# A change to a kernel

A Trainium2 kernel in raw Bass. Each change is traced through the code before it is run; then its result is given, and at the end why.

## The inputs

From the reference program:

~~~python
kernel_name = 'mk_adaln_ffn_d2_seqx_r8_e47c89'
~~~

The reference program's inputs, by name, type and shape:

~~~text
x: float32 [32, 32, 256]
itok_B_0_7: int32 [32]
fside_8xS_0: float32 [8, 32]
L0_cond_weights: float32 [8, 32, 32]
L0_ffn_gate_w: float32 [32, 256]
L0_ffn_w11: float32 [32, 128, 256]
L0_ffn_w33: float32 [32, 128, 256]
L0_ffn_w22: float32 [32, 256, 128]
L0_ffn_sw1: float32 [256, 256]
L0_ffn_sw2: float32 [256, 256]
L0_ffn_sw3: float32 [256, 256]
L1_cond_weights: float32 [8, 32, 32]
L1_ffn_w_up: float32 [512, 256]
L1_ffn_w_down: float32 [256, 512]
~~~

## The kernel

This version passes the check below. Parts that the changes do not touch are left out, as marked.

~~~python
from contextlib import ExitStack
import numpy as np
import concourse.bass as bass
from concourse import mybir
P = 128
B, S, D = 32, 32, 256
N = B * S
NT = N // P
NPAIR = NT // 2
BPT = P // S
KD = D // P
SUBJ = 8
E, INTER = 32, 128
GROUPS, TOPK_G, TOPK = 8, 4, 6
ROUTE_SCALE = 2.5
SHARED = 2
EA = E + SHARED
WCOLS = KD * 2 * INTER + D
TILES_MAX = N * TOPK // P + E - 1
TILES = -(-TILES_MAX // 8) * 8
UNROLL = 8
YR = 4
YG_EARLY = 2
ROW = D + E
STEPS = TILES // 2
ROUNDS = STEPS // UNROLL
LAST_TILES = TILES_MAX - 2 * (STEPS - 1)
HOT = 4
UP = 512
KU = UP // P
QMAX = 127.0
EPS = 1e-5
MAGIC = 12582912.0
# ... lines 34 to 37 left out
ALU = mybir.AluOpType
ACT = mybir.ActivationFunctionType
AX = mybir.AxisListType
C_ID = 0
C_HAD = C_ID + P
C_LOWER = C_HAD + 3 * P
C_IOTA = C_LOWER + P
C_DIAG = C_IOTA + P
C_TOKEN = C_DIAG + BPT
C_END = C_TOKEN + NT
def build(nc, x, subj_rows, bias, gate, experts, cond, w_up, w_down, consts, out, xf_dram, y_dram):
    ctx = ExitStack()
    with ctx:
        def sb(name, shape, dt=F32):
            return ctx.enter_context(nc.sbuf_tensor(name, shape, dt))
        def sem(name):
            return ctx.enter_context(nc.semaphore(name))
        ps = ctx.enter_context(nc.psum_tensor("ps", [P, 8, 512], F32))
        X = sb("X", [P, NT, D])
        cst = sb("cst", [P, C_END])
        ident, had, lower = (cst[:, c:c + P] for c in (C_ID, C_HAD, C_LOWER))
        had_rows = [cst[:, C_HAD + a * P:C_HAD + (a + 2) * P] for a in range(KD)]
# ... lines 60 to 67 left out
        magic = sb("magic", [P, 1])
# ... lines 69 to 78 left out
        cond_bd = sb("cond_bd", [P, 2, NT, P])
# ... lines 80 to 112 left out
        W = sb("W", [P, EA, WCOLS])
        wflat = W[:, :, :].rearrange("p e c -> p (e c)")
        NR = UP
        r, r2, r3, r4 = ([wflat[:, n * NR:(n + 1) * NR].rearrange("p (m n) -> p m n", m=KU) for n in (2 * m, 2 * m + 1)]
                         for m in range(4))
        yg_late = wflat[:, 8 * NR:8 * NR + (NT - YG_EARLY) * TOPK * D].rearrange("p (i k d) -> p i k d", i=NT - YG_EARLY, k=TOPK)
        def yg(i, k):
            if i >= YG_EARLY:
                return yg_late[:, i - YG_EARLY, k, :]
            area, at = (xT_area, rows_area)[(i * TOPK + k) // NT], (i * TOPK + k) % NT
            return area[:, at * D:(at + 1) * D]
        L1_AT = 8 * NR + (NT - YG_EARLY) * TOPK * D
        q1t = wflat[:, L1_AT:L1_AT + NT * D].rearrange("p (i d) -> p i d", i=NT)
        xcT = wflat[:, L1_AT + NT * D:L1_AT + 2 * NT * D].rearrange("p (a n) -> p a n", a=KD)
        sg = sb("sg", [P, 2, 2, INTER])
        h = sb("h", [P, 2, 2, P])
        xg_area = sb("xg_area", [P, UNROLL * 2 * ROW])
        xg = xg_area[:, :].rearrange("p (u t d) -> p u t d", u=UNROLL, t=2)
        xgT_area = sb("xgT_area", [P, 2 * 512])
        xgT = xgT_area[:, :].rearrange("p (u t k n) -> p u t k n", u=2, t=2, k=KD)
        q1T = xgT_area[:, :].bitcast(BF16).rearrange("p (k n) -> p k n", k=KD)
        y_area = sb("y_area", [P, YR * 2 * D])
        yv = y_area[:, :].rearrange("p (u c) -> p u c", u=YR)
        hot_row = y_area[:, 0:HOT * TOPK * P // 2].bitcast(F16).rearrange("p (r c k) -> p r c k", r=HOT, k=TOPK)
        HT = HOT * TOPK * TILES // 2
        hot_tile, token_tile = (xg_area[:, n * HT:(n + 1) * HT].bitcast(F16).rearrange("p (r c k) -> p r c k", r=HOT, k=TOPK)
                                for n in range(2))
        up_s, down_s = xT_area[:, 0:1024], xT_area[:, 1024:2048]
        w_abs = sb("w_abs", [P, 2])
        w_tot = sb("w_tot", [P, 2])
        w_inv = sb("w_inv", [P, 2])
        w_up_scaled = sb("w_up_scaled", [P, 1])
        wt_area = sb("wt_area", [P, 2048])
        w_now = wt_area[:, :].rearrange("p (u t c) -> p u t c", u=2, t=2)
        w_t = rows_area[:, :].rearrange("p (n c) -> p n c", n=2)
        q2T = wt_area[:, 0:512].bitcast(BF16).rearrange("p (t a n) -> p t a n", t=2, a=KU)
        wc_area = sb("wc_area", [P, 1024])
        w_c = wc_area[:, :].bitcast(BF16).rearrange("p (n c) -> p n c", n=2)
        q2t = wc_area[:, :].rearrange("p (t c) -> p t c", t=2)
        tern = sb("tern", [P, 2, KD * UP], BF16)
        amax1, m1, qs1, f1, fsq, guard2, amax2, m2, qs2, f2 = (
            sb(n, [P, NT]) for n in "amax1 m1 qs1 f1 fsq guard2 amax2 m2 qs2 f2".split())
        def named(names):
            return [sem(name) for name in names.split()]
        cst_in, small_in, x_in, gate_in, wq_in, sw_in, w_in, xf_out, out_done = named(
            "cst_in small_in x_in gate_in wq_in sw_in w_in xf_out out_done")
        xg_in = named(" ".join(f"xg_in{u}" for u in range(UNROLL)))
        y_out = named(" ".join(f"y_out{u}" for u in range(YR)))
        yg_in = [named(" ".join(f"yg_in{i}_{k}" for k in range(TOPK))) for i in range(NT)]
        sums_psum, x_ready = named("sums_psum x_ready")
        filled, cond_ready, rows_psum, rows_ready, xT_psum, xT_ready, logits_psum, scores_ready = named(
            "filled cond_ready rows_psum rows_ready xT_psum xT_ready logits_psum scores_ready")
        w_abs_ready, w_tot_psum, w_inv_ready, w_t_ready, tern_ready = named("w_abs_ready w_tot_psum w_inv_ready w_t_ready tern_ready")
        sgu, ssg, sh, sy = named("sh_gu_ready sh_sg_ready sh_h_ready sh_y_done")
        base_ready, chosen_ready, rank_psum, place_ready, tile_e_ready, tile_e_psum, expert_ready, tile8_ready, token_tile_ready, hot_ready, hot_used, slots_ready = named(
            "base_ready chosen_ready rank_psum place_ready tile_e_ready tile_e_psum expert_ready tile8_ready token_tile_ready hot_ready hot_used slots_ready")
        xa_psum, xgT_ready, gu_ready, sg_ready, h_ready, w_now_ready, y_psum, y_copied = named(
            "xa_psum xgT_ready gu_ready sg_ready h_ready w_now_ready y_psum y_copied")
        fetch_ready, xc_psum, xcT_ready, hd_psum = named("fetch_ready xc_psum xcT_ready hd_psum")
        qs1_ready, q1t_ready, q1_ready, q1T_psum, q1T_ready = named("qs1_ready q1t_ready q1_ready q1T_psum q1T_ready")
        up_psum, r_ready, r2_ready, mixed_ready, f_psum = named("up_psum r_ready r2_ready mixed_ready f_psum")
        qs2_ready, q2t_ready, q2_ready, q2T_psum, q2T_ready, d_psum, final_ready = named(
            "qs2_ready q2t_ready q2_ready q2T_psum q2T_ready d_psum final_ready")
        zeroed, blank, cw_ready, cw_out, mark_ready = named("zeroed blank cw_ready cw_out mark_ready")
        dve_chain = sem("dve_chain")
        block = ctx.enter_context(nc.Block())
        SH = SHARED * NPAIR
        WCHUNK = 4
        W_FIRST = 2 * WCHUNK
        flat2 = "p t c -> p (t c)"
        def tiles_in(u, last):
            return LAST_TILES if last and u == UNROLL - 1 else 2
        @block.sync
        def _(sp):
            sp.dma_start(cst[:, :], consts).then_inc(cst_in, 16)
            sp.dma_start(subj[:, :], subj_rows).then_inc(small_in, 16)
            sp.dma_start(bias_s[:, :], bias).then_inc(small_in, 16)
            sp.dma_start(cond_w[:, :, :, :], cond).then_inc(small_in, 16)
            sp.dma_start(X[:, :, :], x).then_inc(x_in, 16)
            sp.dma_start(gate_s[:, :, :], gate).then_inc(gate_in, 16)
            sp.dma_start(W[:, E:EA, :], experts[E:EA].rearrange("e p c -> p e c")).then_inc(sw_in, 16)
            def load_experts(e):
                sp.dma_start(W[:, e:e + WCHUNK, :], experts[e:e + WCHUNK].rearrange("e p c -> p e c")).then_inc(w_in, 16)
# ... lines 196 to 222 left out
            for i in range(NT):
                sp.wait_ge(final_ready, i + 1)
                sp.dma_start(out[i], X[:, i, :]).then_inc(out_done, 16)
            sp.wait_ge(out_done, 16 * NT)
        @block.gpsimd
        def _(pool):
# ... lines 229 to 236 left out
            nc.gpsimd.tensor_copy(lowerb[:, :], lower)
            nc.gpsimd.tensor_copy(iota_k[:, :, :], iota.unsqueeze(2).broadcast_to([P, P, TOPK])).then_inc(filled, 1)
            def gather(s):
                for t in range(tiles_in(s % UNROLL, s == STEPS - 1)):
                    nc.gpsimd.indirect_dma_start(xg[:, s % UNROLL, t, :], None, xf_dram,
                                                 bass.IndirectOffsetOnAxis(slot_token[:, 2 * s + t:2 * s + t + 1], 0)
                                                 ).then_inc(xg_in[s % UNROLL], 16)
# ... lines 244 to 256 left out
            for i in range(NT):
                if i == YG_EARLY:
                    pool.wait_ge(y_copied, STEPS)
                for k in range(TOPK):
                    nc.gpsimd.indirect_dma_start(yg(i, k), None, y_dram,
                                                 bass.IndirectOffsetOnAxis(fetch[:, i, k:k + 1], 0)).then_inc(yg_in[i][k], 16)
        def experts_of(engine, s0, steps):
            _, es = nc.values_load_multi_w_load_instructions(
                expert_of[0:1, bass.ds(s0 * 2, 2 * steps)], engines=[engine], min_val=0, max_val=E - 1,
                skip_runtime_bounds_check_because="the row counts experts that end and is capped at E - 1")
            return es
        def halfbank(b):
            return ps[:, b, :].rearrange("p (t c) -> p t c", t=2)
        @block.tensor
        def _(pe):
            T = nc.tensor
            pe.wait_ge(x_in, 16)
            for i in range(NT):
                pe.wait_ge(cond_ready, i // 2 + 1)
                T.matmul(halfbank(i // 2)[:, i % 2, :], cond_bd[:, 0, i, :], X[:, i, :], start=True, stop=True).then_inc(rows_psum, 1)
            pe.wait_ge(filled, 1)
            for q in range(NPAIR):
# ... lines 279 to 281 left out
                for t in range(2):
                    for k in range(KD):
                        at = k * 256 + t * P
                        mm = T.transpose(ps[:, 4 + q % 2, at:at + P], rows[:, 2 * q + t, k * P:(k + 1) * P], ident)
                mm.then_inc(xT_psum, 1)
            pe.wait_ge(gate_in, 16)
            for i in range(NT):
                pe.wait_ge(xT_ready, i // 2 + 1)
                for k in range(KD):
                    mm = T.matmul(ps[:, 7, i * E:(i + 1) * E], xT[:, k, i * P:(i + 1) * P], gate_s[:, k, :],
                                  start=(k == 0), stop=(k == KD - 1))
            mm.then_inc(logits_psum, 1)
            def sh_gate_up(s):
                e, q = E + s // NPAIR, s % NPAIR
                for c in range(2):
                    for k in range(KD):
                        at = k * 256 + c * INTER
                        mm = T.matmul(halfbank(4 + s % 2)[:, c, :], W[:, e, at:at + INTER], xT[:, k, q * 256:(q + 1) * 256],
                                      start=(k == 0), stop=(k == KD - 1))
                mm.then_inc(sgu, 1)
            def sh_down(s):
                e, q = E + s // NPAIR, s % NPAIR
                if e == E:
                    T.matmul(ps[:, q, :], ident, X[:, 2 * q:2 * q + 2, :].rearrange(flat2),
                             start=True, stop=False, skip_group_check=True)
                pe.wait_ge(sh, s + 1)
                for t in range(2):
                    mm = T.matmul(halfbank(q)[:, t, :], h[:, s % 2, t, :], W[:, e, 512:512 + D],
                                  start=False, stop=(e == EA - 1), skip_group_check=True)
                mm.then_inc(sy, 1)
            def ranks():
                pe.wait_ge(chosen_ready, 1)
                T.matmul(ps[:, 7, 256:512], lowerb[:, :], chosen[:, :, :].rearrange("p i e -> p (i e)"), start=True, stop=False)
                for j in range(NT - 1):
                    mm = T.matmul(ps[:, 7, 256 + (j + 1) * E:512].rearrange("p (i e) -> p i e", e=E), onesb[:, :],
                                  chosen[:, j, :].unsqueeze(1).broadcast_to([P, NT - 1 - j, E]),
                                  start=False, stop=(j == NT - 2))
                for j in range(NT):
                    mm = T.matmul(ps[:, 7, 0:E], onesb[:, :], chosen[:, j, :], start=(j == 0), stop=(j == NT - 1))
                mm.then_inc(rank_psum, 1)
            def tile_experts():
                pe.wait_ge(tile_e_ready, 1)
                pe.wait_ge(place_ready, 1)
                T.matmul(ps[0:1, 7, 64:64 + TILES], tile_e[:, :], ident[:, 0:TILES], start=True, stop=True).then_inc(tile_e_psum, 1)
            def invert(i):
                pe.wait_ge(token_tile_ready, i + 1)
                pe.wait_ge(expert_ready, 1)
                for k in range(TOPK):
                    mm = T.matmul(ps[:, 7, 160:160 + TILES], hot_row[:, i % HOT, :, k], token_tile[:, i % HOT, :, k],
                                  start=(i == 0 and k == 0), stop=(i == NT - 1 and k == TOPK - 1))
                mm.then_inc(hot_used, 1)
# ... lines 333 to 355 left out
            def turn_in(s0, u, n=2):
                pe.wait_ge(xg_in[u % UNROLL], s0 * (32 // UNROLL) + 32 * (u // UNROLL) + 16 * n)
                for t in range(n):
                    for k in range(KD):
                        at = (2 * t + k) * P
                        mm = T.transpose(ps[:, u % 2, at:at + P], xg[:, u % UNROLL, t, k * P:(k + 1) * P], ident)
                mm.then_inc(xa_psum, 1)
            def gate_up(s0, u, n=2):
                pe.wait_ge(w_now_ready, s0 + (u + 1))
                pe.wait_ge(xgT_ready, s0 + (u + 1))
                for t in range(n):
                    for c in range(2):
                        for k in range(KD):
                            at = k * 256 + c * INTER
                            mm = T.matmul(halfbank(2 + u % 2)[:, t, c * P:(c + 1) * P], w_now[:, u % 2, t, at:at + INTER],
                                          xgT[:, u % 2, t, k, :], start=(k == 0), stop=(k == KD - 1))
                mm.then_inc(gu_ready, 1)
            def down(es, s0, u, n=2, first=False):
                pe.wait_ge(h_ready, s0 + (u + 1))
                if not first:
                    pe.wait_ge(y_copied, s0 + (u - 1))
                for t, e in enumerate(es[2 * u:2 * u + n]):
                    mm = T.matmul(halfbank(6 + u % 2)[:, t, :], h[:, u % 2, t, :],
                                  W[:, bass.ds(e, 1), 512:512 + D], start=True, stop=True)
                mm.then_inc(y_psum, 1)
            def round_(s0, first=False, last=False):
                es = experts_of(mybir.EngineType.PE, s0, UNROLL)
                for u in range(UNROLL):
                    if not last or u + 2 < UNROLL:
                        turn_in(s0, u + 2, tiles_in(u + 2, last))
                    if not last or u + 1 < UNROLL:
                        gate_up(s0, u + 1, tiles_in(u + 1, last))
                    down(es, s0, u, tiles_in(u, last), first and u < 2)
# ... lines 389 to 393 left out
            pe.wait_ge(base_ready, NPAIR)
            gate_up(0, 0)
            round_(0, first=True)
            pe.wait_ge(w_abs_ready, 1)
            T.matmul(ps[:, 5, 0:2], ones[:, :], w_abs[:, :], start=True, stop=True).then_inc(w_tot_psum, 1)
            with pe.Fori(1, ROUNDS - 1) as it:
                round_(it * UNROLL)
            round_(STEPS - UNROLL, last=True)
            def sums(i):
                if i >= 1:
                    pe.wait_ge(x_ready, i)
                for k in range(TOPK):
                    pe.wait_ge(yg_in[i][k], 16)
                    mm = T.matmul(ps[:, 6, 0:D], ident, yg(i, k), start=(k == 0), stop=(k == TOPK - 1))
                mm.then_inc(sums_psum, 1)
            def condition1(i):
                pe.wait_ge(x_ready, i + 1)
                if i == 0:
                    pe.wait_ge(cond_ready, NPAIR + NPAIR)
                else:
                    pe.wait_ge(xcT_ready, i)
                for a in range(KD):
                    mm = T.matmul(ps[:, 0, a * P:(a + 1) * P], X[:, i, a * P:(a + 1) * P], cond_bd[:, 1, i, :],
                                  start=True, stop=True)
                mm.then_inc(xc_psum, 1)
            def hadamard1(i):
                pe.wait_ge(xcT_ready, i + 1)
                if i >= 1:
                    pe.wait_ge(q1T_ready, i)
                for a in range(KD):
                    mm = T.matmul(ps[:, 1, 0:D], xcT[:, a, i * P:(i + 1) * P], had_rows[a], start=(a == 0), stop=(a == KD - 1))
                mm.then_inc(hd_psum, 1)
            def turn1(i):
                pe.wait_ge(q1_ready, i + 1)
                for k in range(KD):
                    mm = T.transpose(ps[:, 1, k * P:(k + 1) * P], q1t[:, i, k * P:(k + 1) * P], ident)
                mm.then_inc(q1T_psum, 1)
            def up(i):
                pe.wait_ge(q1T_ready, i + 1)
                if i == 0:
                    pe.wait_ge(tern_ready, 1)
                if i >= 2:
                    pe.wait_ge(r_ready, i - 1)
                for m in range(KU):
                    for k in range(KD):
                        mm = T.matmul(ps[:, 2 + i % 2, m * P:(m + 1) * P], tern[:, 0, k * UP + m * P:k * UP + (m + 1) * P],
                                      q1T[:, k, i * P:(i + 1) * P], start=(k == 0), stop=(k == KD - 1))
                mm.then_inc(up_psum, 1)
            def hadamard2(i):
                pe.wait_ge(mixed_ready, i + 1)
                if i >= 2:
                    pe.wait_ge(q2T_ready, i - 1)
                for a in range(KU):
                    mm = T.matmul(ps[:, 4 + i % 2, a * P:(a + 1) * P], r4[i % 2][:, a, :], had, start=True, stop=True)
                mm.then_inc(f_psum, 1)
            def turn2(i):
                pe.wait_ge(q2_ready, i + 1)
                for a in range(KU):
                    mm = T.transpose(ps[:, 4 + i % 2, a * P:(a + 1) * P], q2t[:, i % 2, a * P:(a + 1) * P], ident)
                mm.then_inc(q2T_psum, 1)
            def down2(i):
                pe.wait_ge(q2T_ready, i + 1)
                if i >= 1:
                    pe.wait_ge(final_ready, i)
                for a in range(KU):
                    mm = T.matmul(ps[:, 7, 0:D], q2T[:, i % 2, a, :], tern[:, 1, a * D:(a + 1) * D],
                                  start=(a == 0), stop=(a == KU - 1))
                mm.then_inc(d_psum, 1)
            pe.wait_ge(y_copied, STEPS)
            for j in range(NT + 4):
                for step, lag in ((sums, 0), (down2, 4), (turn1, 1), (hadamard2, 2), (condition1, 0), (up, 1), (hadamard1, 0), (turn2, 3)):
                    if 0 <= j - lag < NT:
                        step(j - lag)
        @block.scalar
        def _(act):
            A = nc.scalar
            for i in range(NT):
                act.wait_ge(rows_psum, i // 2 * 2 + 2)
                A.activation(rows[:, i, :], halfbank(i // 2)[:, i % 2, :], ACT.Identity, bias=bias_row[:, i:i + 1]
                             ).then_inc(rows_ready, 1)
            act.wait_ge(logits_psum, 1)
            A.activation(scores[:, :, :].rearrange("p i e -> p (i e)"), ps[:, 7, 0:NT * E], ACT.Sigmoid).then_inc(scores_ready, 1)
            def sh_silu(s):
                act.wait_ge(sgu, s + 1)
                A.activation(sg[:, s % 2, :, :].rearrange(flat2), halfbank(4 + s % 2)[:, 0, :], ACT.Silu).then_inc(ssg, 1)
            def base(q):
                act.wait_ge(sy, SH - NPAIR + q + 1)
                A.copy(X[:, 2 * q:2 * q + 2, :].rearrange(flat2), ps[:, q, :]).then_inc(base_ready, 1)
            def scale_tile(i):
                act.wait_ge(hot_ready, i + 1)
                if i >= HOT:
                    act.wait_ge(hot_used, i + 1 - HOT)
                A.activation(token_tile[:, i % HOT, :, :], hot_tile[:, i % HOT, :, :], ACT.Copy, scale=token[:, i:i + 1]
                             ).then_inc(token_tile_ready, 1)
            for s in range(4):
# ... lines 489 to 500 left out
            def copy_w(es, s0, u, n=2):
                if not isinstance(s0, int) or s0 + u >= 2:
                    act.wait_ge(gu_ready, s0 + (u - 1))
                for t, e in enumerate(es[:n]):
                    ins = A.copy(w_now[:, u % 2, t, :], W[:, bass.ds(e, 1), 0:KD * 2 * INTER].rearrange("p a c -> p (a c)"))
                ins.then_inc(w_now_ready, 1)
# ... lines 507 to 511 left out
            def copy_in(s0, u, n=2):
                act.wait_ge(xa_psum, s0 + (u + 1))
                A.copy(xgT_area[:, u % 2 * 512:u % 2 * 512 + n * D], ps[:, u % 2, 0:n * D]).then_inc(xgT_ready, 1)
            def silu(s0, u, n=2):
                act.wait_ge(gu_ready, s0 + (u + 1))
                A.activation(sg[:, u % 2, 0:n, :], halfbank(2 + u % 2)[:, 0:n, 0:INTER], ACT.Silu).then_inc(sg_ready, 1)
            def round_(s0, last=False):
                es = experts_of(mybir.EngineType.Activation, s0 + 2, UNROLL - 2 if last else UNROLL)
                for u in range(UNROLL):
                    if not last or u + 2 < UNROLL:
                        copy_in(s0, u + 2, tiles_in(u + 2, last))
                        copy_w(es[2 * u:], s0, u + 2, tiles_in(u + 2, last))
                    if not last or u + 1 < UNROLL:
                        silu(s0, u + 1, tiles_in(u + 1, last))
# ... lines 526 to 530 left out
            act.wait_ge(w_inv_ready, 1)
            for n, w in enumerate((up_s, down_s)):
                ins = A.activation(w_t[:, n, :], w, ACT.Identity, bias=magic[:, :], scale=w_inv[:, n:n + 1])
            ins.then_inc(w_t_ready, 1)
            with act.Fori(1, ROUNDS - 1) as it:
                round_(it * UNROLL)
            round_(STEPS - UNROLL, last=True)
            def copy_xc(i):
                act.wait_ge(xc_psum, i + 1)
                A.copy(xcT[:, :, i * P:(i + 1) * P], ps[:, 0, 0:D].rearrange("p (a n) -> p a n", a=KD)).then_inc(xcT_ready, 1)
            def round1(i):
                act.wait_ge(qs1_ready, i + 1)
                A.activation(q1t[:, i, :], ps[:, 1, 0:D], ACT.Identity, bias=magic[:, :], scale=qs1[:, i:i + 1]
                             ).then_inc(q1t_ready, 1)
            def copy_q1(i):
                act.wait_ge(q1T_psum, i + 1)
                A.activation(q1T[:, :, i * P:(i + 1) * P], ps[:, 1, 0:D].rearrange("p (k n) -> p k n", k=KD), ACT.Identity,
                             bias=neg_magic[:, :]).then_inc(q1T_ready, 1)
            def squared_relu(i):
                act.wait_ge(up_psum, i + 1)
                if i >= 2:
                    act.wait_ge(mixed_ready, i - 1)
                A.activation(r[i % 2], ps[:, 2 + i % 2, :].rearrange("p (m n) -> p m n", m=KU), ACT.Relu).then_inc(r_ready, 1)
                act.wait_ge(r_ready, i + 1)
                A.activation(r2[i % 2], r[i % 2], ACT.Square).then_inc(r2_ready, 1)
            def round2(i):
                act.wait_ge(qs2_ready, i + 1)
                if i >= 2:
                    act.wait_ge(q2T_psum, i - 1)
                A.activation(q2t[:, i % 2, :], ps[:, 4 + i % 2, :], ACT.Identity, bias=magic[:, :], scale=qs2[:, i:i + 1]
                             ).then_inc(q2t_ready, 1)
            def copy_q2(i):
                act.wait_ge(q2T_psum, i + 1)
                if i >= 2:
                    act.wait_ge(d_psum, i - 1)
                A.activation(q2T[:, i % 2, :, :], ps[:, 4 + i % 2, :].rearrange("p (a n) -> p a n", a=KU), ACT.Identity,
                             bias=neg_magic[:, :]).then_inc(q2T_ready, 1)
            for j in range(NT + 4):
                for step, lag in ((copy_q2, 4), (round1, 1), (round2, 3), (copy_q1, 1), (copy_xc, 0), (squared_relu, 1)):
                    if 0 <= j - lag < NT:
                        step(j - lag)
        @block.vector
        def _(v):
            chained = [0]
            def link(ins):
                chained[0] += 1
                ins.then_inc(dve_chain, 1)
                v.wait_ge(dve_chain, chained[0])
            V = nc.vector
            def bc(ap, dims, shape):
                for d in dims:
                    ap = ap.unsqueeze(d)
                return ap.broadcast_to(shape)
            v.wait_ge(cst_in, 16)
            v.wait_ge(small_in, 48)
            link(V.tensor_copy(subj_f[:, :], subj[:, :]))
            link(V.tensor_tensor(subj_mask[:, :, :], bc(subj_f[:, :], [2], [P, NT, SUBJ]), bc(iota[:, 0:SUBJ], [1], [P, NT, SUBJ]),
                                 ALU.is_equal))
            link(V.tensor_tensor(bias_t[:, :, :], bc(bias_s[:, :], [1], [P, NT, SUBJ]), subj_mask[:, :, :], ALU.mult))
            V.tensor_reduce(bias_row[:, :], bias_t[:, :, :], AX.X, ALU.add)
            def spread(area):
                return area[:, :].rearrange("p (i n s) -> p i n s", i=NT, n=SUBJ)
            def condition(layer, cond_t, i0, n):
                at = slice(i0, i0 + n)
                link(V.tensor_tensor(cond_t[:, at, :, :], bc(cond_w[:, layer, :, :], [1], [P, n, SUBJ, S]),
                                     bc(subj_mask[:, at, :], [3], [P, n, SUBJ, S]), ALU.mult))
                link(V.tensor_reduce(cond_sel[:, layer, at, :], cond_t[:, at, :, :].rearrange("p i n s -> p i s n"), AX.X, ALU.add))
                V.tensor_tensor(cond_bd[:, layer, at, :].rearrange("p i (j s) -> p i j s", j=BPT),
                                bc(cond_sel[:, layer, at, :], [2], [P, n, BPT, S]),
                                bc(bc(diag, [1], [P, n, BPT]), [3], [P, n, BPT, S]), ALU.mult).then_inc(cond_ready, 1)
            for i in range(0, NT, 2):
                condition(0, spread(y_area), i, 2)
# ... lines 603 to 606 left out
            def sh_mul(s):
                v.wait_ge(ssg, s + 1)
                V.tensor_tensor(h[:, s % 2, :, :].rearrange(flat2), sg[:, s % 2, :, :].rearrange(flat2), halfbank(4 + s % 2)[:, 1, :],
                                ALU.mult).then_inc(sh, 1)
            groups = [P, NT, GROUPS, E // GROUPS]
            def grouped(t):
                return t[:, :, :].rearrange("p i (g m) -> p i g m", g=GROUPS)
# ... lines 614 to 634 left out
            link(V.tensor_scalar(smask[:, :, :], smask[:, :, :], 0.0, None, ALU.is_ge))
            V.scalar_tensor_tensor(chosen[:, :, :], srep[:, :, :], 0.0, smask[:, :, :], ALU.is_lt, ALU.mult).then_inc(chosen_ready, 1)
            v.wait_ge(chosen_ready, 1)
            sh_mul(1)
# ... lines 639 to 643 left out
            link(V.tensor_scalar(begun[:, :], tiles_end[:, :], token[:, 0:1], None, ALU.is_le))
            V.tensor_reduce(tile_e[:, :], begun[:, :], AX.X, ALU.add).then_inc(tile_e_ready, 1)
            rank = ps[:, 7, 256:512].rearrange("p (i e) -> p i e", e=E)
            link(V.tensor_scalar(slots_from[:, :], tiles_from[:, :], float(P), 1.0, ALU.mult, ALU.add))
            V.tensor_tensor(place[:, :, :], rank, bc(slots_from[:, :], [1], [P, NT, E]), ALU.add).then_inc(place_ready, 1)
            v.wait_ge(place_ready, 1)
            link(V.tensor_tensor(place[:, :, :], place[:, :, :], chosen[:, :, :], ALU.mult))
# ... lines 651 to 656 left out
            link(V.scalar_tensor_tensor(turn8[:, :, :], tile8[:, :, :], -float(P), place8[:, :, :], ALU.mult, ALU.add))
            V.tensor_scalar(part8[:, :, :], turn8[:, :, :], 1.0, None, ALU.subtract).then_inc(tile8_ready, 1)
            v.wait_ge(tile8_ready, 1)
            v.wait_ge(tile_e_psum, 1)
            V.tensor_scalar(expert_of[:, :], ps[0:1, 7, 64:64 + TILES], float(E - 1), None, ALU.min).then_inc(expert_ready, 1)
            def one_hot(i):
                if i >= HOT:
                    v.wait_ge(hot_used, i + 1 - HOT)
                V.tensor_tensor(hot_row[:, i % HOT, :, :], iota_k[:, :, :], bc(part8[:, i, 0:TOPK], [1], [P, P, TOPK]), ALU.is_equal)
                V.tensor_tensor(hot_tile[:, i % HOT, :, :], iota_k[:, 0:TILES, :], bc(tile8[:, i, 0:TOPK], [1], [P, TILES, TOPK]),
                                ALU.is_equal).then_inc(hot_ready, 1)
            def weigh():
                link(V.tensor_tensor(scores[:, :, :], scores[:, :, :], chosen[:, :, :], ALU.mult))
                link(V.tensor_reduce(wsum[:, :], scores[:, :, :], AX.X, ALU.add))
                link(V.reciprocal(wrec[:, :], wsum[:, :]))
                V.scalar_tensor_tensor(scores[:, :, :], scores[:, :, :], ROUTE_SCALE, bc(wrec[:, :], [2], [P, NT, E]),
                                       ALU.mult, ALU.mult).then_inc(cw_ready, 1)
                V.tensor_scalar(fetch[:, :, :], place8[:, :, :], 1.0, None, ALU.subtract).then_inc(fetch_ready, 1)
            def marks():
                link(V.tensor_scalar(step_f[:, :], tiles_end[0:1, E - 1:E], 0.5, 0.25, ALU.mult, ALU.add))
                link(V.tensor_scalar(step_f[:, :], step_f[:, :], MAGIC, MAGIC, ALU.add, ALU.subtract))
                link(V.tensor_scalar(mark_f[:, :], iota[0:1, 0:YR], -1.0, step_f[:, :], ALU.mult, ALU.add))
                link(V.tensor_scalar(mark_f[:, :], mark_f[:, :], 1.0 / YR, 0.5 - 0.5 / YR, ALU.mult, ALU.add))
                link(V.tensor_scalar(mark_f[:, :], mark_f[:, :], MAGIC, MAGIC, ALU.add, ALU.subtract))
                V.tensor_scalar(mark[:, :], mark_f[:, :], 16.0, None, ALU.mult).then_inc(mark_ready, 1)
            for i in range(NT):
                one_hot(i)
# ... lines 684 to 692 left out
            marks()
            def weight_sums():
                v.wait_ge(wq_in, 32)
                V.tensor_reduce(w_abs[:, 0:1], up_s, AX.X, ALU.add, apply_absolute_value=True)
                V.tensor_reduce(w_abs[:, 1:2], down_s, AX.X, ALU.add, apply_absolute_value=True).then_inc(w_abs_ready, 1)
            def weight_scales():
                v.wait_ge(w_tot_psum, 1)
                link(V.tensor_scalar(w_tot[:, :], ps[:, 5, 0:2], 1.0 / (UP * D), EPS, ALU.mult, ALU.max))
                V.reciprocal(w_inv[:, :], w_tot[:, :]).then_inc(w_inv_ready, 1)
                V.tensor_scalar(w_up_scaled[:, :], w_tot[:, 0:1], float(D) ** -0.5, None, ALU.mult)
            def ternary():
                v.wait_ge(w_t_ready, 1)
                link(V.tensor_scalar(w_c, w_t, MAGIC, 1.0, ALU.subtract, ALU.min))
                V.tensor_scalar(tern[:, :, :], w_c, -1.0, None, ALU.max).then_inc(tern_ready, 1)
            def condition1(q):
                if q == 0:
                    v.wait_ge(xf_out, 16)
                condition(1, spread(rows_area), 2 * q, 2)
            def mul(s0, u, n=2):
                v.wait_ge(sg_ready, s0 + (u + 1))
                V.tensor_tensor(h[:, u % 2, 0:n, :], sg[:, u % 2, 0:n, :], halfbank(2 + u % 2)[:, 0:n, INTER:], ALU.mult
                                ).then_inc(h_ready, 1)
            def copy_y(es, s0, u, n=2, first=False):
                v.wait_ge(y_psum, s0 + (u + 1))
                if not first or u >= YR:
                    v.wait_ge(y_out[u % YR], s0 * (16 // YR) + 16 * (u // YR))
                for t, e in enumerate(es[2 * u:2 * u + n]):
                    ins = V.tensor_scalar(yv[:, u % YR, t * D:(t + 1) * D], halfbank(6 + u % 2)[:, t, :],
                                          xg[:, u, t, bass.ds(e + D, 1)], None, ALU.mult)
                ins.then_inc(y_copied, 1)
            def round_(s0, first=False, last=False):
                es = experts_of(mybir.EngineType.DVE, s0, UNROLL)
                for u in range(UNROLL):
                    if not last or u + 1 < UNROLL:
                        mul(s0, u + 1, tiles_in(u + 1, last))
                    copy_y(es, s0, u, tiles_in(u, last), first)
                    if first and u < NPAIR:
                        condition1(u)
                    elif first and u == NPAIR:
                        weight_sums()
            mul(0, 0)
            round_(0, first=True)
            weight_scales()
            with v.Fori(1, ROUNDS - 1) as it:
                round_(it * UNROLL)
            ternary()
            round_(STEPS - UNROLL, last=True)
            def add(i):
                v.wait_ge(sums_psum, i + 1)
                V.tensor_tensor(X[:, i, :], ps[:, 6, 0:D], X[:, i, :], ALU.add).then_inc(x_ready, 1)
            def stats1(i):
                v.wait_ge(hd_psum, i + 1)
                at = slice(i, i + 1)
                link(V.tensor_reduce(amax1[:, at], ps[:, 1, 0:D], AX.X, ALU.max, apply_absolute_value=True))
                link(V.tensor_scalar(m1[:, at], amax1[:, at], EPS * float(D) ** 0.5, 1.0 / QMAX, ALU.max, ALU.mult))
                V.reciprocal(qs1[:, at], m1[:, at]).then_inc(qs1_ready, 1)
            def clip1(i):
                v.wait_ge(q1t_ready, i + 1)
                V.tensor_scalar(q1t[:, i, :], q1t[:, i, :], MAGIC + QMAX, MAGIC - QMAX, ALU.min, ALU.max).then_inc(q1_ready, 1)
            def factors1(i):
                at = slice(i, i + 1)
                link(V.tensor_scalar(f1[:, at], m1[:, at], w_up_scaled[:, :], None, ALU.mult))
                link(V.scalar_tensor_tensor(fsq[:, at], f1[:, at], float(UP) ** -0.5, f1[:, at], ALU.mult, ALU.mult))
                link(V.reciprocal(guard2[:, at], fsq[:, at]))
                V.tensor_scalar(guard2[:, at], guard2[:, at], EPS / QMAX, None, ALU.mult)
            def mix(i):
                a, b, c = (t[i % 2].rearrange("p (c d) n -> p c d n", c=2) for t in (r2, r3, r4))
                v.wait_ge(r2_ready, i + 1)
                V.tensor_tensor(b[:, :, 0, :], a[:, :, 0, :], a[:, :, 1, :], ALU.add)
                link(V.tensor_tensor(b[:, :, 1, :], a[:, :, 0, :], a[:, :, 1, :], ALU.subtract))
                if i >= 2:
                    v.wait_ge(f_psum, i - 1)
                V.tensor_tensor(c[:, 0, :, :], b[:, 0, :, :], b[:, 1, :, :], ALU.add)
                V.tensor_tensor(c[:, 1, :, :], b[:, 0, :, :], b[:, 1, :, :], ALU.subtract).then_inc(mixed_ready, 1)
            def stats2(i):
                v.wait_ge(f_psum, i + 1)
                at = slice(i, i + 1)
                link(V.tensor_reduce(amax2[:, at], ps[:, 4 + i % 2, :], AX.X, ALU.max, apply_absolute_value=True))
                link(V.scalar_tensor_tensor(m2[:, at], amax2[:, at], 1.0 / QMAX, guard2[:, at], ALU.mult, ALU.max))
                V.reciprocal(qs2[:, at], m2[:, at]).then_inc(qs2_ready, 1)
                V.scalar_tensor_tensor(f2[:, at], m2[:, at], w_tot[:, 1:2], fsq[:, at], ALU.mult, ALU.mult)
            def clip2(i):
                v.wait_ge(q2t_ready, i + 1)
                q = q2t[:, i % 2, :]
                V.tensor_scalar(q, q, MAGIC + QMAX, MAGIC - QMAX, ALU.min, ALU.max).then_inc(q2_ready, 1)
            def final(i):
                v.wait_ge(d_psum, i + 1)
                V.scalar_tensor_tensor(X[:, i, :], ps[:, 7, 0:D], f2[:, i:i + 1], X[:, i, :], ALU.mult, ALU.add).then_inc(final_ready, 1)
            for j in range(NT + 4):
                for step, lag in ((add, 0), (stats1, 1), (mix, 2), (clip1, 1), (clip2, 3), (factors1, 1), (stats2, 2), (final, 4)):
                    if 0 <= j - lag < NT:
                        step(j - lag)
def hadamard(n):
    m = np.ones((1, 1), np.float32)
    while m.shape[0] < n:
        m = np.block([[m, m], [m, -m]])
    return m
def constants():
    c = np.zeros((P, C_END), np.float32)
    c[:, C_ID:C_ID + P] = np.eye(P)
    c[:, C_HAD:C_HAD + 3 * P] = np.concatenate([hadamard(P), hadamard(P), -hadamard(P)], 1)
    c[:, C_LOWER:C_LOWER + P] = np.arange(P)[:, None] < np.arange(P)
    c[:, C_IOTA:C_IOTA + P] = np.arange(P)
    c[:, C_DIAG:C_DIAG + BPT] = np.arange(P)[:, None] // S == np.arange(BPT)
    c[:, C_TOKEN:C_TOKEN + NT] = np.arange(P)[:, None] + P * np.arange(NT)
    return c
def kernel(**inputs):
    import concourse.bacc as _bacc
# ... lines 801 to 804 left out
    def cond(w):
        return np.tile(w.transpose(1, 0, 2), (BPT, 1, 1))
    def inward(w):
        t = np.swapaxes(w, -1, -2)
        t = t.reshape(*t.shape[:-2], KD, P, t.shape[-1])
        return np.swapaxes(t, -3, -2)
    def expert(w1, w3, w2):
        gu = np.concatenate([inward(w1), inward(w3)], -1).reshape(-1, P, KD * 2 * INTER)
        return np.concatenate([gu, np.swapaxes(w2, -1, -2)], -1)
    sw = [a["L0_ffn_sw1"].reshape(SHARED, INTER, D), a["L0_ffn_sw3"].reshape(SHARED, INTER, D),
          a["L0_ffn_sw2"].reshape(D, SHARED, INTER).transpose(1, 0, 2)]
    arrays = {
        "x": x,
        "subj_rows": np.repeat(subj.reshape(NT, BPT).T, S, axis=0),
        "bias": np.tile(a["fside_8xS_0"].T, (BPT, 1)),
# ... lines 820 to 828 left out
    aps = {k: nc.dram_tensor(f"in_{k}", v.shape, mybir.dt.from_np(v.dtype), kind="ExternalInput").ap() for k, v in arrays.items()}
    out = nc.dram_tensor("out_0", (NT, P, D), F32, kind="ExternalOutput").ap()
    xf_dram = nc.dram_tensor("xf_rows", (N, ROW), F32).ap()
    y_dram = nc.dram_tensor("y_rows", (P * TILES, D), F32).ap()
# ... lines 833 to 836 left out
~~~

## The check

Each version is built for the chip and then run in the instruction-level simulator with its race detector on. The run must end, and the outputs must be finite and agree with the reference within bounds. A version can fail by a data race, a semaphore race, a deadlock, NaN or inf, wrong values, a read of memory that it has not written, or a refusal by the build. The simulator fills memory that was never written with NaN and refuses most reads of bytes that still belong to an earlier tile.

## Change 1, to the kernel above

~~~diff
--- before.py
+++ after.py
@@ -141,7 +141,8 @@
         w_abs = sb("w_abs", [P, 2])
         w_tot = sb("w_tot", [P, 2])
         w_inv = sb("w_inv", [P, 2])
-        w_up_scaled = sb("w_up_scaled", [P, 1])
+        up_sq = sb("up_sq", [P, 1])
+        up_guard = sb("up_guard", [P, 1])
         wt_area = sb("wt_area", [P, 2048])
         w_now = wt_area[:, :].rearrange("p (u t c) -> p u t c", u=2, t=2)
         w_t = rows_area[:, :].rearrange("p (n c) -> p n c", n=2)
@@ -150,8 +151,8 @@
         w_c = wc_area[:, :].bitcast(BF16).rearrange("p (n c) -> p n c", n=2)
         q2t = wc_area[:, :].rearrange("p (t c) -> p t c", t=2)
         tern = sb("tern", [P, 2, KD * UP], BF16)
-        amax1, m1, qs1, f1, fsq, guard2, amax2, m2, qs2, f2 = (
-            sb(n, [P, NT]) for n in "amax1 m1 qs1 f1 fsq guard2 amax2 m2 qs2 f2".split())
+        amax1, m1, qs1, fsq, guard2, amax2, m2, qs2, f2 = (
+            sb(n, [P, NT]) for n in "amax1 m1 qs1 fsq guard2 amax2 m2 qs2 f2".split())
         def named(names):
             return [sem(name) for name in names.split()]
         cst_in, small_in, x_in, gate_in, wq_in, sw_in, w_in, xf_out, out_done = named(
@@ -169,10 +170,10 @@
         xa_psum, xgT_ready, gu_ready, sg_ready, h_ready, w_now_ready, y_psum, y_copied = named(
             "xa_psum xgT_ready gu_ready sg_ready h_ready w_now_ready y_psum y_copied")
         fetch_ready, xc_psum, xcT_ready, hd_psum = named("fetch_ready xc_psum xcT_ready hd_psum")
-        qs1_ready, q1t_ready, q1_ready, q1T_psum, q1T_ready = named("qs1_ready q1t_ready q1_ready q1T_psum q1T_ready")
+        qs1_ready, q1t_ready, q1T_psum, q1T_ready = named("qs1_ready q1t_ready q1T_psum q1T_ready")
         up_psum, r_ready, r2_ready, mixed_ready, f_psum = named("up_psum r_ready r2_ready mixed_ready f_psum")
-        qs2_ready, q2t_ready, q2_ready, q2T_psum, q2T_ready, d_psum, final_ready = named(
-            "qs2_ready q2t_ready q2_ready q2T_psum q2T_ready d_psum final_ready")
+        qs2_ready, q2t_ready, q2T_psum, q2T_ready, d_psum, final_ready = named(
+            "qs2_ready q2t_ready q2T_psum q2T_ready d_psum final_ready")
         zeroed, blank, cw_ready, cw_out, mark_ready = named("zeroed blank cw_ready cw_out mark_ready")
         dve_chain = sem("dve_chain")
         block = ctx.enter_context(nc.Block())
@@ -265,6 +266,8 @@
                 expert_of[0:1, bass.ds(s0 * 2, 2 * steps)], engines=[engine], min_val=0, max_val=E - 1,
                 skip_runtime_bounds_check_because="the row counts experts that end and is capped at E - 1")
             return es
+        def half(b, i):
+            return ps[:, b, i % 2 * D:(i % 2 + 1) * D]
         def halfbank(b):
             return ps[:, b, :].rearrange("p (t c) -> p t c", t=2)
         @block.tensor
@@ -400,33 +403,33 @@
                 round_(it * UNROLL)
             round_(STEPS - UNROLL, last=True)
             def sums(i):
-                if i >= 1:
-                    pe.wait_ge(x_ready, i)
+                if i >= 2:
+                    pe.wait_ge(x_ready, i - 1)
                 for k in range(TOPK):
                     pe.wait_ge(yg_in[i][k], 16)
-                    mm = T.matmul(ps[:, 6, 0:D], ident, yg(i, k), start=(k == 0), stop=(k == TOPK - 1))
+                    mm = T.matmul(half(6, i), ident, yg(i, k), start=(k == 0), stop=(k == TOPK - 1))
                 mm.then_inc(sums_psum, 1)
             def condition1(i):
                 pe.wait_ge(x_ready, i + 1)
                 if i == 0:
                     pe.wait_ge(cond_ready, NPAIR + NPAIR)
-                else:
-                    pe.wait_ge(xcT_ready, i)
+                if i >= 2:
+                    pe.wait_ge(xcT_ready, i - 1)
                 for a in range(KD):
-                    mm = T.matmul(ps[:, 0, a * P:(a + 1) * P], X[:, i, a * P:(a + 1) * P], cond_bd[:, 1, i, :],
+                    mm = T.matmul(half(0, i)[:, a * P:(a + 1) * P], X[:, i, a * P:(a + 1) * P], cond_bd[:, 1, i, :],
                                   start=True, stop=True)
                 mm.then_inc(xc_psum, 1)
             def hadamard1(i):
                 pe.wait_ge(xcT_ready, i + 1)
-                if i >= 1:
-                    pe.wait_ge(q1T_ready, i)
+                if i >= 2:
+                    pe.wait_ge(q1T_ready, i - 1)
                 for a in range(KD):
-                    mm = T.matmul(ps[:, 1, 0:D], xcT[:, a, i * P:(i + 1) * P], had_rows[a], start=(a == 0), stop=(a == KD - 1))
+                    mm = T.matmul(half(1, i), xcT[:, a, i * P:(i + 1) * P], had_rows[a], start=(a == 0), stop=(a == KD - 1))
                 mm.then_inc(hd_psum, 1)
             def turn1(i):
-                pe.wait_ge(q1_ready, i + 1)
+                pe.wait_ge(q1t_ready, i + 1)
                 for k in range(KD):
-                    mm = T.transpose(ps[:, 1, k * P:(k + 1) * P], q1t[:, i, k * P:(k + 1) * P], ident)
+                    mm = T.transpose(half(1, i)[:, k * P:(k + 1) * P], q1t[:, i, k * P:(k + 1) * P], ident)
                 mm.then_inc(q1T_psum, 1)
             def up(i):
                 pe.wait_ge(q1T_ready, i + 1)
@@ -447,21 +450,21 @@
                     mm = T.matmul(ps[:, 4 + i % 2, a * P:(a + 1) * P], r4[i % 2][:, a, :], had, start=True, stop=True)
                 mm.then_inc(f_psum, 1)
             def turn2(i):
-                pe.wait_ge(q2_ready, i + 1)
+                pe.wait_ge(q2t_ready, i + 1)
                 for a in range(KU):
                     mm = T.transpose(ps[:, 4 + i % 2, a * P:(a + 1) * P], q2t[:, i % 2, a * P:(a + 1) * P], ident)
                 mm.then_inc(q2T_psum, 1)
             def down2(i):
                 pe.wait_ge(q2T_ready, i + 1)
-                if i >= 1:
-                    pe.wait_ge(final_ready, i)
+                if i >= 2:
+                    pe.wait_ge(final_ready, i - 1)
                 for a in range(KU):
-                    mm = T.matmul(ps[:, 7, 0:D], q2T[:, i % 2, a, :], tern[:, 1, a * D:(a + 1) * D],
+                    mm = T.matmul(half(7, i), q2T[:, i % 2, a, :], tern[:, 1, a * D:(a + 1) * D],
                                   start=(a == 0), stop=(a == KU - 1))
                 mm.then_inc(d_psum, 1)
             pe.wait_ge(y_copied, STEPS)
-            for j in range(NT + 4):
-                for step, lag in ((sums, 0), (down2, 4), (turn1, 1), (hadamard2, 2), (condition1, 0), (up, 1), (hadamard1, 0), (turn2, 3)):
+            for j in range(NT + 5):
+                for step, lag in ((turn2, 4), (down2, 5), (sums, 0), (turn1, 1), (hadamard2, 2), (condition1, 0), (up, 1), (hadamard1, 0)):
                     if 0 <= j - lag < NT:
                         step(j - lag)
         @block.scalar
@@ -537,14 +540,14 @@
             round_(STEPS - UNROLL, last=True)
             def copy_xc(i):
                 act.wait_ge(xc_psum, i + 1)
-                A.copy(xcT[:, :, i * P:(i + 1) * P], ps[:, 0, 0:D].rearrange("p (a n) -> p a n", a=KD)).then_inc(xcT_ready, 1)
+                A.copy(xcT[:, :, i * P:(i + 1) * P], half(0, i).rearrange("p (a n) -> p a n", a=KD)).then_inc(xcT_ready, 1)
             def round1(i):
                 act.wait_ge(qs1_ready, i + 1)
-                A.activation(q1t[:, i, :], ps[:, 1, 0:D], ACT.Identity, bias=magic[:, :], scale=qs1[:, i:i + 1]
+                A.activation(q1t[:, i, :], half(1, i), ACT.Identity, bias=magic[:, :], scale=qs1[:, i:i + 1]
                              ).then_inc(q1t_ready, 1)
             def copy_q1(i):
                 act.wait_ge(q1T_psum, i + 1)
-                A.activation(q1T[:, :, i * P:(i + 1) * P], ps[:, 1, 0:D].rearrange("p (k n) -> p k n", k=KD), ACT.Identity,
+                A.activation(q1T[:, :, i * P:(i + 1) * P], half(1, i).rearrange("p (k n) -> p k n", k=KD), ACT.Identity,
                              bias=neg_magic[:, :]).then_inc(q1T_ready, 1)
             def squared_relu(i):
                 act.wait_ge(up_psum, i + 1)
@@ -566,7 +569,7 @@
                 A.activation(q2T[:, i % 2, :, :], ps[:, 4 + i % 2, :].rearrange("p (a n) -> p a n", a=KU), ACT.Identity,
                              bias=neg_magic[:, :]).then_inc(q2T_ready, 1)
             for j in range(NT + 4):
-                for step, lag in ((copy_q2, 4), (round1, 1), (round2, 3), (copy_q1, 1), (copy_xc, 0), (squared_relu, 1)):
+                for step, lag in ((round1, 1), (copy_q1, 1), (round2, 3), (copy_xc, 0), (squared_relu, 1), (copy_q2, 4)):
                     if 0 <= j - lag < NT:
                         step(j - lag)
         @block.vector
@@ -699,7 +702,9 @@
                 v.wait_ge(w_tot_psum, 1)
                 link(V.tensor_scalar(w_tot[:, :], ps[:, 5, 0:2], 1.0 / (UP * D), EPS, ALU.mult, ALU.max))
                 V.reciprocal(w_inv[:, :], w_tot[:, :]).then_inc(w_inv_ready, 1)
-                V.tensor_scalar(w_up_scaled[:, :], w_tot[:, 0:1], float(D) ** -0.5, None, ALU.mult)
+                link(V.scalar_tensor_tensor(up_sq[:, :], w_tot[:, 0:1], float(D) ** -1 * float(UP) ** -0.5, w_tot[:, 0:1], ALU.mult, ALU.mult))
+                link(V.reciprocal(up_guard[:, :], up_sq[:, :]))
+                V.tensor_scalar(up_guard[:, :], up_guard[:, :], EPS / QMAX, None, ALU.mult)
             def ternary():
                 v.wait_ge(w_t_ready, 1)
                 link(V.tensor_scalar(w_c, w_t, MAGIC, 1.0, ALU.subtract, ALU.min))
@@ -739,22 +744,17 @@
             round_(STEPS - UNROLL, last=True)
             def add(i):
                 v.wait_ge(sums_psum, i + 1)
-                V.tensor_tensor(X[:, i, :], ps[:, 6, 0:D], X[:, i, :], ALU.add).then_inc(x_ready, 1)
+                V.tensor_tensor(X[:, i, :], half(6, i), X[:, i, :], ALU.add).then_inc(x_ready, 1)
             def stats1(i):
                 v.wait_ge(hd_psum, i + 1)
                 at = slice(i, i + 1)
-                link(V.tensor_reduce(amax1[:, at], ps[:, 1, 0:D], AX.X, ALU.max, apply_absolute_value=True))
+                link(V.tensor_reduce(amax1[:, at], half(1, i), AX.X, ALU.max, apply_absolute_value=True))
                 link(V.tensor_scalar(m1[:, at], amax1[:, at], EPS * float(D) ** 0.5, 1.0 / QMAX, ALU.max, ALU.mult))
                 V.reciprocal(qs1[:, at], m1[:, at]).then_inc(qs1_ready, 1)
-            def clip1(i):
-                v.wait_ge(q1t_ready, i + 1)
-                V.tensor_scalar(q1t[:, i, :], q1t[:, i, :], MAGIC + QMAX, MAGIC - QMAX, ALU.min, ALU.max).then_inc(q1_ready, 1)
             def factors1(i):
                 at = slice(i, i + 1)
-                link(V.tensor_scalar(f1[:, at], m1[:, at], w_up_scaled[:, :], None, ALU.mult))
-                link(V.scalar_tensor_tensor(fsq[:, at], f1[:, at], float(UP) ** -0.5, f1[:, at], ALU.mult, ALU.mult))
-                link(V.reciprocal(guard2[:, at], fsq[:, at]))
-                V.tensor_scalar(guard2[:, at], guard2[:, at], EPS / QMAX, None, ALU.mult)
+                V.scalar_tensor_tensor(fsq[:, at], m1[:, at], up_sq[:, :], m1[:, at], ALU.mult, ALU.mult)
+                V.scalar_tensor_tensor(guard2[:, at], qs1[:, at], up_guard[:, :], qs1[:, at], ALU.mult, ALU.mult)
             def mix(i):
                 a, b, c = (t[i % 2].rearrange("p (c d) n -> p c d n", c=2) for t in (r2, r3, r4))
                 v.wait_ge(r2_ready, i + 1)
@@ -771,15 +771,11 @@
                 link(V.scalar_tensor_tensor(m2[:, at], amax2[:, at], 1.0 / QMAX, guard2[:, at], ALU.mult, ALU.max))
                 V.reciprocal(qs2[:, at], m2[:, at]).then_inc(qs2_ready, 1)
                 V.scalar_tensor_tensor(f2[:, at], m2[:, at], w_tot[:, 1:2], fsq[:, at], ALU.mult, ALU.mult)
-            def clip2(i):
-                v.wait_ge(q2t_ready, i + 1)
-                q = q2t[:, i % 2, :]
-                V.tensor_scalar(q, q, MAGIC + QMAX, MAGIC - QMAX, ALU.min, ALU.max).then_inc(q2_ready, 1)
             def final(i):
                 v.wait_ge(d_psum, i + 1)
-                V.scalar_tensor_tensor(X[:, i, :], ps[:, 7, 0:D], f2[:, i:i + 1], X[:, i, :], ALU.mult, ALU.add).then_inc(final_ready, 1)
-            for j in range(NT + 4):
-                for step, lag in ((add, 0), (stats1, 1), (mix, 2), (clip1, 1), (clip2, 3), (factors1, 1), (stats2, 2), (final, 4)):
+                V.scalar_tensor_tensor(X[:, i, :], half(7, i), f2[:, i:i + 1], X[:, i, :], ALU.mult, ALU.add).then_inc(final_ready, 1)
+            for j in range(NT + 5):
+                for step, lag in ((mix, 2), (add, 0), (final, 5), (factors1, 1), (stats2, 2), (stats1, 0)):
                     if 0 <= j - lag < NT:
                         step(j - lag)
 def hadamard(n):
~~~

### Trace

1. Hunks in order.
 - SBUF names: `w_up_scaled` and `f1` go; `up_sq`, `up_guard` [P,1] arrive.
 - Semaphores `q1_ready` and `q2_ready` go.
 - `half(b, i)`: columns `i % 2 * 256` to +256 of bank b.
 - PE: `sums` to half(6), `condition1` to half(0), `hadamard1` and `turn1` to half(1), `down2` to half(7), with waits one trip weaker; `turn1` and `turn2` wait on `q1t_ready` and `q2t_ready`; new order, `NT + 5` trips.
 - ACT: `half` reads; `copy_q2` moves from first to last.
 - DVE: `weight_scales` computes `up_sq`, `up_guard`; clips removed; `factors1` shortened; new order, `NT + 5` trips.

2. Names. Printed users of `f1`, `w_up_scaled`, `q1_ready` and `q2_ready` are all removed or renamed by the diff. Left-out lines cannot be checked for other uses. NT = 8, D = 256, KD = 2, KU = 4, TOPK = 6.

3. Do the removed clips alter values? `qs1` is the reciprocal of `max(amax1, ..)/127`, so `x*qs1` lies within 127 apart from rounding, and adding MAGIC rounds to an integer. `qs2` is built likewise from `amax2`. The clip was therefore idle, and this closes on `m1` and `m2`.

4. Factors. Before: `fsq = (m1*w_tot*D^-0.5)^2 * UP^-0.5`. After: `m1*up_sq*m1`, with `up_sq = w_tot^2 * D^-1 * UP^-0.5`, the same product. Before: `guard2 = EPS/QMAX / fsq`. After: `qs1*up_guard*qs1`, with `up_guard = EPS/QMAX/up_sq` and `qs1 = 1/m1`, again equal. `up_sq` is linked before its reciprocal, and that reciprocal is linked before the multiply. The last writes of `up_guard` and of `qs1` carry no link of their own, but many waits and linked instructions on DVE lie between `weight_scales` and `factors1`. For `qs1[i]`, `factors1(i)` runs one trip after `stats1(i)`, behind `add(i+1)`'s wait or, for i = 7, behind `mix(6)`'s links. All operands are fp32 in SBUF, so the values hold.

5. Banks 6, 0 and 1. The Trainium skill's PSUM page says two engines in one bank and quadrant collide even at different columns, so halves alone do not separate them. `sums(i)` waits only `x_ready >= i-1`, but `condition1(i-1)`, earlier on PE, waited `x_ready >= i`, so `add(i-1)` is over. `condition1(i)` follows `hadamard1(i-1)`, which waited `xcT_ready >= i`, so `copy_xc(i-1)` is over. `hadamard1(i)` follows `up(i-1)`, which waited `q1T_ready >= i`, so `copy_q1(i-1)` is over. These three banks stay serialized.

6. Bank 7. `down2(i)` waits `final_ready >= i-1`, so only `final(i-2)` is covered. Does another wait cover `final(i-1)`? `final(i-1)` is in DVE trip i+4, after `add(i+4)`. Before `down2(i)` in trip i+5, PE waits `turn2(i+1)`'s `q2t_ready >= i+2`, resting on `stats2(i+1)` in DVE trip i+3, and `q2T_ready >= i+1`, resting on ACT. `condition1(i+4)` waits on `add(i+4)`, which precedes `final(i-1)`. No printed wait orders `down2(7)` after `final(6)`, for instance. In the tail both could run at once, PE writing half 1 and DVE reading half 0 of bank 7. This is a possible collision, provided the pipeline gets that far.

7. Reordering, trip by trip. PE trip j: `turn2(j-4)`, `down2(j-5)`, `sums(j)`, `turn1(j-1)`, `hadamard2(j-2)`, `condition1(j)`, `up(j-1)`, `hadamard1(j)`. ACT trip j: `round1(j-1)`, `copy_q1(j-1)`, `round2(j-3)`, `copy_xc(j)`, `squared_relu(j-1)`, `copy_q2(j-4)`. DVE trip j: `mix(j-2)`, `add(j)`, `final(j-5)`, `factors1(j-1)`, `stats2(j-2)`, `stats1(j)`.
 - Trip 0: `sums(0)`, `add(0)`, `condition1(0)`, `copy_xc(0)`, `hadamard1(0)`, `stats1(0)`. It runs.
 - Trip 1: `round1(0)` has `qs1_ready` 1, then `turn1(0)`, `copy_q1(0)`, `condition1(1)`, `copy_xc(1)`, `up(0)`, `squared_relu(0)`, `hadamard1(1)`. It runs.
 - Trip 2: `mix(0)` has `r2_ready` 1; `hadamard2(0)` has no `q2T_ready` wait; `stats2(0)` follows. It runs.
 - Trip 3: `hadamard2(1)` has no such wait either; ACT's `round2(0)` has `qs2_ready` 1. It runs, with `q2T_ready` still 0.

8. Trip 4. PE: `turn2(0)` has `q2t_ready` 1 and runs; `down2` is absent (j-5 = -1); `sums(4)` runs; `turn1(3)` has `q1t_ready` 4 from `round1(3)`. Next comes `hadamard2(2)`, whose unchanged lines are `if i >= 2: pe.wait_ge(q2T_ready, i - 1)`, so it waits for `q2T_ready >= 1`. Its first wait, `mixed_ready >= 3`, is met by `mix(2)`, first in DVE trip 4. Who raises `q2T_ready`? Only `copy_q2`, and the first call is `copy_q2(0)`, last in ACT trip 4.

9. ACT trip 4: `round1(3)`, `copy_q1(3)` after `turn1(3)`, and `round2(1)` with `qs2_ready` 2 from DVE trip 3 all run (its `q2T_psum` wait is only for i >= 2). Then `copy_xc(4)` executes `act.wait_ge(xc_psum, i + 1)`, that is 5. The fifth increment comes from `condition1(4)`, which stands on PE after `hadamard2(2)`. So PE waits at `hadamard2(2)` for `copy_q2(0)`, while ACT waits at `copy_xc(4)` for `condition1(4)`.

10. Can a queue step over its wait? The skill's tensor page lets PE pull ahead only LDWEIGHTS; matmuls stay in program order, and ACT is strict FIFO. `copy_q2(0)` cannot pass `copy_xc(4)`, and `condition1(4)` cannot pass `hadamard2(2)`. DVE can supply neither semaphore: after `mix(2)`, `add(4)` and `factors1(3)` it waits in `stats2(2)` for `f_psum` 3. In the old order `copy_q2` came first in ACT's trip and `turn2(j-4)` closed PE's previous trip, so the wait was met; the move of `copy_q2` removes that.

11. Weighing. The cycle at trip 4 uses only printed waits and counts and happens on every schedule. The bank 7 overlap of step 6 needs `down2(1)`, in trip 6, which is never reached. The arithmetic and the other banks hold. The forecast is a hang, with PE in `hadamard2(2)` and ACT in `copy_xc(4)`.

Verdict before the run: it deadlocks (chance of passing: 3 in 100).

### Result

The version failed with a data race.

~~~text
RaceCondition: Single-core race (core 0)
READ(qs1) without proper synchronization with prior op WRITE(qs1) which is DVE instruction #263, but this READ is only synchronized with DVE instructions through #262.
Prior Instruction I-3805 : DVE Reciprocal wait:S[dve_chain]>=56 out=[dt.float32@qs1_set:[[8, 128], [1, 1]]] in=[dt.float32@m1_set:[[8, 128], [1, 1]]]  update:S[qs1_ready]++1
Current Instruction I-3809 : DVE TensorScalarPtr out=[dt.float32@guard2_set:[[8, 128], [1, 1]]] in=[dt.float32@qs1_set:[[8, 128], [1, 1]], dt.float32@up_guard_set:[[1, 128], [1, 1]], dt.float32@qs1_set:[[8, 128], [1, 1]]] op0=AluOpType.mult reverse0=False op1=AluOpType.mult reverse1=False apply_transpose=False is_tensor_scalar_addr=False is_scalar_tensor_tensor=True is_tensor_tensor_scan=False negate_second_output=False 
Prior Instruction Traceback:
  File 
~~~

## Trying a fix

The READ of `qs1` by I-3809 is the `guard2` multiply of `factors1(0)`; the unsynchronised WRITE, DVE #263, is the last reciprocal of `stats1(0)`. The link on `m1` reaches only #262. The change made `factors1` read `qs1`. In trip 1 no `mix` runs, and `add(1)` waits for `sums(1)`, which PE issues before `turn1(0)` needs `qs1`. From trip 2 `mix`'s link covers it. A wait on `qs1_ready` supplies the missing order at its reader. Two faults behind it are mended too: `hadamard2(2)` needs `copy_q2(0)`, placed after `copy_xc(4)`, which needs `condition1(4)`; and nothing orders `down2(i)` after `final(i-1)` in bank 7, where separate halves still collide. The traceback is cut.

~~~diff
--- before.py
+++ after.py
@@ -457,6 +457,6 @@
             def down2(i):
                 pe.wait_ge(q2T_ready, i + 1)
-                if i >= 2:
-                    pe.wait_ge(final_ready, i - 1)
+                if i >= 1:
+                    pe.wait_ge(final_ready, i)
                 for a in range(KU):
                     mm = T.matmul(half(7, i), q2T[:, i % 2, a, :], tern[:, 1, a * D:(a + 1) * D],
@@ -570,5 +570,5 @@
                              bias=neg_magic[:, :]).then_inc(q2T_ready, 1)
             for j in range(NT + 4):
-                for step, lag in ((round1, 1), (copy_q1, 1), (round2, 3), (copy_xc, 0), (squared_relu, 1), (copy_q2, 4)):
+                for step, lag in ((round1, 1), (copy_q1, 1), (round2, 3), (copy_q2, 4), (copy_xc, 0), (squared_relu, 1)):
                     if 0 <= j - lag < NT:
                         step(j - lag)
@@ -753,4 +753,5 @@
                 V.reciprocal(qs1[:, at], m1[:, at]).then_inc(qs1_ready, 1)
             def factors1(i):
+                v.wait_ge(qs1_ready, i + 1)
                 at = slice(i, i + 1)
                 V.scalar_tensor_tensor(fsq[:, at], m1[:, at], up_sq[:, :], m1[:, at], ALU.mult, ALU.mult)
~~~

`stats1(i)` has already issued increment i + 1 when `factors1(i)` waits, so the new wait must be met. `copy_q2(j-4)` needs only `turn2(j-4)`, first in PE's trip, and now precedes `copy_xc(j)`, which breaks the cycle. `down2(i)` waits for `final(i-1)`, one DVE trip earlier, so no new cycle forms. The remaining risk is an ordering that left-out lines supply or break, or a small numerical shift; both look slight. Chance of passing: 90 in 100.

The patched version passed the check.

The run confirms that no race or deadlock remains in the simulator; the patched version was not run on a chip. The `qs1_ready` wait cures the race; a wait at the end of `stats1` would serve too. The `copy_q2` and `down2` hunks were not tested alone. "needs only `turn2(j-4)`" is false: from i = 2 it also has `act.wait_ge(d_psum, i - 1)`, met a trip earlier. Given up: `down2(i)` beside `final(i-1)`.

## Why change 1 failed

The deciding rule is that DVE program order alone does not order a read after a write; it comes from the message and from the Trainium skill's VectorE page. A link or a wait on the write's own semaphore supplies that order.

The old `factors1` never read `qs1`; it linked `fsq` and took its reciprocal.

Chip harm is unclear: that page measured stale reads between consecutive ops, and one intervening op removed them; here `add(1)` and the `fsq` op intervene.

The trace in hindsight. Step 4 went wrong. It asked about this very pair and closed it with "`factors1(i)` runs one trip after `stats1(i)`, behind `add(i+1)`'s wait". It assumed that any wait on DVE in between orders the Reciprocal. `sums(1)` itself waits only on `yg_in`, since its `x_ready` wait starts at `i >= 2`. Running trip 1 by hand would have shown it: `mix(j-2)`, `final(j-5)` and `stats2(j-2)` are all absent, so no link falls between.

The cycle of steps 8 to 10 stands on the printed code, but it lies in trip 4, after the race, and no run showed it. The patched version lacks it, since `copy_q2` stands before `copy_xc` on ACT. The bank 7 overlap of step 6 was not shown by a run either; the patched version restores `pe.wait_ge(final_ready, i)`. Step 11 ranked the hang first without a race check of trip 1.

To carry over. When a change makes a VectorE instruction read a result of an earlier VectorE instruction, find an explicit drain between them, or a wait ahead of the read that the write itself, or a later compute instruction of that engine, satisfies, directly or through other engines, and test it also in the first and last trips of the pipeline, where steps that usually supply links are absent.
